# A change to a kernel

A Trainium2 kernel in raw Bass. Each change is traced through the code before it is run; then its result is given, and at the end why.

## The inputs

The reference program's inputs, by name, type and shape:

~~~text
x: float32 [12500, 16]
src: int32 [412500]
dst: int32 [412500]
edge_attr_8: float32 [412500, 8]
edge_weight1: float32 [412500, 1]
L0_gnn_edge_w: float32 [3, 8, 256]
L0_gnn_edge_b: float32 [3, 256]
L0_gnn_root_w: float32 [3, 16, 16]
L0_gnn_root_b: float32 [3, 16]
L0_gnn_bn_gamma: float32 [2, 16]
L0_gnn_bn_beta: float32 [2, 16]
L0_gnn_pred_w: float32 [16, 16]
L0_gnn_pred_b: float32 [16]
L1_gnn_W: float32 [16, 16]
L1_gnn_b: float32 [16]
~~~

## The kernel

This version passes the check below. Parts that the changes do not touch are left out, as marked.

~~~python
import numpy as np
import concourse.bass as bass
from concourse import mybir
from contextlib import ExitStack
F32, BF16, F16, I32 = mybir.dt.float32, mybir.dt.bfloat16, mybir.dt.float16, mybir.dt.int32
F32R = mybir.dt.float32r
ALU = mybir.AluOpType
ACT = mybir.ActivationFunctionType
AX = mybir.AxisListType
P = 128
N, D, EF, E, LAYERS = 12500, 16, 8, 412500, 3
FB = EF + 1
ROW = FB * D
NB = -(-N // P)
NPAD = NB * P
LAST = N - (NB - 1) * P
T = 26
CHUNKS = 124
STREAM = T * CHUNKS
EPAD = P * STREAM
SLOTS = 2
GB = 7
GROUPS = NB // GB
CW = ROW + D
PER_BANK = 512 // CW
TP = 8
TH = 5
HALVES = ((0, TH), (TH, TP))
TG = T - TP
ZONES = 4
NEAR = 25
BANKS = 4
HEAD = 4
W0, W1, W2 = 104, 64, 62
PE_EDGES = TP * P
FAR = 2.0 ** 90
BIG = 1.5e38
LN_EPS = BN_EPS = 1e-5
assert EPAD >= E and E > (P - 1) * STREAM and GROUPS * GB == NB and GROUPS % SLOTS == 0
assert CHUNKS % SLOTS == 0 and CHUNKS <= P and ZONES * NEAR >= NB and TH * D <= P
assert W0 * W1 * W2 == EPAD and STREAM % W2 == 0
class Count:
    def __init__(self, sem):
        self.sem, self.n = sem, 0
def build(nc, io):
    ctx = ExitStack()
    def sb(name, shape, dt=F32):
        return ctx.enter_context(nc.sbuf_tensor(name, shape, dt))
    def sem(name):
        return Count(ctx.enter_context(nc.semaphore(name)))
    def slots(make, name, *a):
        return [make(f"{name}{s}", *a) for s in range(SLOTS)]
    with ctx:
        conv_table = nc.dram_tensor("conv_table", (NPAD, ROW), F32, kind="Internal").ap()
        max_table = nc.dram_tensor("max_table", (NPAD, D), F32, kind="Internal").ap()
        scanned = nc.dram_tensor("scanned", (EPAD, D), F32, kind="Internal").ap()
        key_rows = nc.dram_tensor("key_rows", (CHUNKS, PE_EDGES), F16, kind="Internal").ap()
        near_rows = nc.dram_tensor("near_rows", (CHUNKS, PE_EDGES), F16, kind="Internal").ap()
        conv_rows = conv_table.rearrange("(b p) c -> p b c", p=P)
        scanned_rows = scanned.rearrange("(p t) c -> p (t c)", p=P)
        src = sb("src", [P, STREAM], I32)
        same = sb("same", [P, STREAM], BF16)
        x = sb("x_res", [P, NB, D])
        h = sb("h", [P, NB, D])
        agg = sb("agg", [P, NB, D])
        root = sb("root", [P, NB, D])
        tmp = sb("tmp", [P, NB, D])
        ident = sb("ident", [P, P])
        ones = sb("ones", [P, P])
        lanes = sb("lanes", [P, P])
        real = sb("real", [P, 1])
# ... lines 72 to 98 left out
        G = slots(sb, "gathered", [P, T, ROW])
# ... lines 100 to 102 left out
        parts = [sb(f"part{k}", [P, ZONES * NEAR, D], F32R) for k in range(2)]
        zone_lane = sb("zone_lane", [P, ZONES + 1])
        near_mask = sb("near_mask", [P, NEAR, D], BF16)
        keys = slots(sb, "keys", [P, PE_EDGES], F16)
        nears = slots(sb, "nears", [P, PE_EDGES], F16)
        apart = slots(sb, "apart", [P, PE_EDGES], F16)
        hot_key = slots(sb, "hot_key", [P, ZONES, PE_EDGES], F32R)
        not_near = slots(sb, "not_near", [P, PE_EDGES], BF16)
        xe = slots(sb, "xe", [P, 2 * TH * D])
        xeT = sb("xeT", [TH * D, P])
        dst = G[1][:, :, :].rearrange("p t c -> p (t c)")[:, 0:STREAM].bitcast(I32)
        pe_src, pe_tmp = (t[0:CHUNKS, :, :].rearrange("p b d -> p (b d)")[:, 0:PE_EDGES].bitcast(I32)
                          for t in (agg, tmp))
        hs = slots(sb, "hs", [P, GB * D + 1])
        hT = slots(sb, "hT", [GB * D + 1, P])
        rows = slots(sb, "rows", [P, GB, ROW])
        pT = [ctx.enter_context(nc.psum_tensor(f"pT{s}", [P, 512], F32)) for s in range(SLOTS)]
        pY = [ctx.enter_context(nc.psum_tensor(f"pY{s}", [P, 3, 512], F32)) for s in range(SLOTS)]
        pE = pY[0]
        pG = [b[:, 0:NEAR * D] for b in (pY[0][:, 2, :], pY[1][:, 0, :], pY[1][:, 1, :], pY[1][:, 2, :])]
        s_first = sem("s_first")
        s_in = sem("s_in")
        s_w = sem("s_w")
        s_init = sem("s_init")
        s_free = slots(sem, "s_free")
        s_idx = slots(sem, "s_idx")
        s_run = slots(sem, "s_run")
        s_runfree = slots(sem, "s_runfree")
        s_step = sem("s_step")
        s_found = sem("s_found")
        s_hs = slots(sem, "s_hs")
        s_tr = slots(sem, "s_tr")
        s_hT = slots(sem, "s_hT")
        s_mm = slots(sem, "s_mm")
        s_rows = slots(sem, "s_rows")
        s_rowsfree = slots(sem, "s_rowsfree")
        s_keys = sem("s_keys")
        s_hotk = slots(sem, "s_hotk")
        s_gath = sem("s_gath")
        s_pick = sem("s_pick")
        s_xt = sem("s_xt")
        s_xeT = sem("s_xeT")
        s_prod = sem("s_prod")
        s_rowsG = sem("s_rowsG")
        s_abs = sem("s_abs")
        s_v = sem("s_v")
        s_p = sem("s_p")
        s_a = sem("s_a")
        s_tab = sem("s_tab")
        s_out = sem("s_out")
        tick = {e: sem(f"s_tick_{e}") for e in ("pool", "act", "dve", "pe", "sp")}
        programs = {e: [] for e in ("sync", "gpsimd", "scalar", "vector", "tensor")}
        def on(engine):
            return programs[engine].append
        def gate(eng, who, s, value):
            eng.wait_ge(s.sem, value)
            if who in ("pool", "act", "sp"):
                eng.sem_inc(tick[who].sem, 1)
        def bump(s, n=1):
            s.n += n
            return s.n
        first_loads = [(node_id, io["node_id"]), (row_first, io["row_first"]), (dst, io["dst"]), (x, io["x"]),
                       (ident, io["ident"]), (conv_w, io["conv_w"][0])]
        loads = [(pe_src, io["pe_src"]), (src, io["src"]), (lanes, io["lanes"]),
                 (real, io["real"]), (lin_w, io["lin_w"]), (gamma, io["gamma"]), (beta, io["beta"]),
                 (edge_i, io["borders"]), (zone_lane, io["zone_lane"]), (near_mask, io["near_mask"]),
                 (row_i, io["borders_row"]), (edge_w, io["edge_w"][0])]
        def sync_start(e):
            for lot, s in ((first_loads, s_first), (loads, s_in)):
                for tile, ap in lot:
                    e.dma_start(tile[tuple(slice(None) for _ in tile.shape)], ap).then_inc(s.sem, 16)
        on("sync")(sync_start)
        bump(s_in, 16 * len(loads))
        IN_ALL = s_in.n
        FIRST_ALL = bump(s_first, 16 * len(first_loads))
        def step(e, ins):
            ins.then_inc(s_step.sem, 1)
            s_step.n += 1
            e.wait_ge(s_step.sem, s_step.n)
        def tt(e, out, a, b, op):
            return e.tensor_tensor(out, a, b, op)
        INIT_ALL = 2 + 2 * SLOTS
        zone_f = nears[0][0:CHUNKS, :]
        def vector_start(e):
            e.memset(ones[:, :], 1.0).then_inc(s_init.sem, 1)
            for s in range(SLOTS):
                e.memset(hs[s][:, :], 1.0).then_inc(s_init.sem, 1)
                e.memset(run[s][:, :, :], 0.0).then_inc(s_init.sem, 1)
                e.sem_inc(s_free[s].sem, 1)
                if TP < 2 * TH:
                    e.memset(xe[s][:, TP * D:], 0.0)
                e.memset(parts[s][:, NB:ZONES * NEAR, :].bitcast(F32), 0.0)
            e.memset(carry[:, D:D + 1], 1.0).then_inc(s_init.sem, 1)
            e.wait_ge(s_first.sem, FIRST_ALL)
            e.wait_ge(s_init.sem, INIT_ALL)
        def vector_same(e):
            step(e, e.memset(same[:, 0:1], 0.0))
            e.tensor_tensor(same[:, 1:STREAM], dst[:, 1:STREAM], dst[:, 0:STREAM - 1], ALU.is_equal)
        def vector_masks(e):
# ... lines 202 to 224 left out
            step(e, e.tensor_scalar(pe_tmp, pe_tmp, 7, None, ALU.logical_shift_right))
            step(e, e.tensor_copy(keys[1][0:CHUNKS, :], pe_tmp))
            step(e, e.tensor_scalar(pe_src, pe_src, P - 1, None, ALU.bitwise_and))
            e.scalar_tensor_tensor(keys[0][0:CHUNKS, :], zone_f, float(P), pe_src, ALU.mult,
                                   ALU.add).then_inc(s_v.sem, 1)
        on("vector")(vector_start)
        on("vector")(vector_same)
        def masks_and_keys():
            on("vector")(vector_masks)
            v = bump(s_v)
            def sync_keys(e):
                e.wait_ge(s_v.sem, v)
                for ap, half in ((key_rows, keys[0]), (near_rows, keys[1])):
                    e.dma_start(ap, half[0:CHUNKS, :]).then_inc(s_keys.sem, 16)
                e.wait_ge(s_keys.sem, 32)
            on("sync")(sync_keys)
        def credits(name, engine, counts):
            def f(e):
                for c in counts:
                    e.sem_inc(c.sem, 1)
            on(engine)(f)
            for c in counts:
                c.n = 1
        for c in s_free:
            c.n = 1
        credits("sp", "sync", s_runfree + s_rowsfree)
        credits("pe", "tensor", s_tr + s_mm + [s_prod])
        credits("dve", "vector", [s_pick] * BANKS)
        s_pick.n = BANKS
# ... lines 254 to 258 left out
        def spread(t):
            return t.unsqueeze(2).to_broadcast([P, NB, D])
        def norm_relu():
            a0 = s_a.n
            bump(s_a)
            bump(s_v)
            v0 = s_v.n
            def vec(e):
                step(e, e.tensor_reduce(stat[:, :], x[:, :, :], AX.X, ALU.add))
                step(e, e.tensor_scalar(stat[:, :], stat[:, :], 1.0 / D, None, ALU.mult))
                step(e, tt(e, h[:, :, :], x[:, :, :], spread(stat[:, :]), ALU.subtract))
                step(e, tt(e, tmp[:, :, :], h[:, :, :], h[:, :, :], ALU.mult))
                step(e, e.tensor_reduce(stat2[:, :], tmp[:, :, :], AX.X, ALU.add))
                e.tensor_scalar(stat2[:, :], stat2[:, :], 1.0 / D, LN_EPS, ALU.mult,
                                ALU.add).then_inc(s_v.sem, 1)
                e.wait_ge(s_a.sem, a0 + 1)
                step(e, e.reciprocal(stat2[:, :], stat[:, :]))
                step(e, tt(e, tmp[:, :, :], h[:, :, :], spread(stat2[:, :]), ALU.mult))
                step(e, e.tensor_scalar(h[:, :, :], tmp[:, :, :], 0.0, None, ALU.max))
            on("vector")(vec)
            def act(e):
                e.wait_ge(s_v.sem, v0)
                e.activation(stat[:, :], stat2[:, :], ACT.Sqrt).then_inc(s_a.sem, 1)
            on("scalar")(act)
            publish_h()
        def publish_h():
            bump(s_v)
            on("vector")(lambda e: e.memset(sink[:, :], 0.0).then_inc(s_v.sem, 1))
        def node_product(weights, width, out_fn, store, wait_weights=None):
            v_ready = s_v.n
            b = {k: [c.n for c in cs] for k, cs in
                 dict(hs=s_hs, tr=s_tr, hT=s_hT, mm=s_mm, rows=s_rows, rf=s_rowsfree).items()}
            per_bank = 512 // width if width * GB > 512 else GB
            pieces = [(k, min(per_bank, GB - k)) for k in range(0, GB, per_bank)]
            store_sems = slots(sem, f"s_store{len(programs['sync'])}_") if store else None
            it = GROUPS // SLOTS
            def act_stage(e, i, s):
                hf = h[:, :, :].rearrange("p b d -> p (b d)")
                e.copy(hs[s][:, 0:GB * D], hf[:, bass.ds((i * SLOTS + s) * GB * D, GB * D)]
                       ).then_inc(s_hs[s].sem, 1)
            def act_pair(e, i, more):
                for s in range(SLOTS):
                    gate(e, "act", s_tr[s], i + (b["tr"][s] + 1))
                    if more:
                        act_stage(e, i + 1, s)
                    gate(e, "act", s_mm[s], i + b["mm"][s])
                    e.copy(hT[s][:, :], pT[s][0:GB * D + 1, 0:P]).then_inc(s_hT[s].sem, 1)
            def act(e):
                e.wait_ge(s_v.sem, v_ready)
                for s in range(SLOTS):
                    e.wait_ge(s_tr[s].sem, b["tr"][s])
                    act_stage(e, 0, s)
                with e.Fori(0, it - 1) as i:
                    act_pair(e, i, True)
                act_pair(e, it - 1, False)
            on("scalar")(act)
            def pe_turn(e, i, s):
                gate(e, "pe", s_hs[s], i + (b["hs"][s] + 1))
                e.transpose(pT[s][0:GB * D + 1, 0:P], hs[s][:, :], ident[:, :]).then_inc(s_tr[s].sem, 1)
            def pe_pair(e, i, more):
                for s in range(SLOTS):
                    gate(e, "pe", s_hT[s], i + (b["hT"][s] + 1))
                    if more:
                        pe_turn(e, i + 1, s)
                    gate(e, "pe", s_rows[s], i + b["rows"][s])
                    for n, (k, m) in enumerate(pieces):
                        ins = e.matmul(pY[s][:, n, 0:m * width], hT[s][:, :],
                                       weights[:, k * width:(k + m) * width], start=True, stop=True)
                    ins.then_inc(s_mm[s].sem, 1)
            def pe(e):
                if wait_weights is not None:
                    e.wait_ge(wait_weights[0].sem, wait_weights[1])
                for s in range(SLOTS):
                    pe_turn(e, 0, s)
                with e.Fori(0, it - 1) as i:
                    pe_pair(e, i, True)
                pe_pair(e, it - 1, False)
            on("tensor")(pe)
            def vec(e):
                with e.Fori(0, GROUPS // SLOTS) as i:
                    for s in range(SLOTS):
                        gate(e, "dve", s_mm[s], i + b["mm"][s] + 1)
                        if store:
                            gate(e, "dve", s_rowsfree[s], i + b["rf"][s])
                        for n, (k, m) in enumerate(pieces):
                            ps = pY[s][:, n, 0:m * width].rearrange("p (b c) -> p b c", c=width)
                            ins = out_fn(e, s, ps, i * SLOTS + s, k, m)
                        ins.then_inc(s_rows[s].sem, 1)
            on("vector")(vec)
            if store:
                def sp(e):
                    with e.Fori(0, it) as i:
                        for s in range(SLOTS):
                            gate(e, "sp", s_rows[s], i + b["rows"][s] + 1)
                            e.dma_start(conv_rows[:, bass.ds((i * SLOTS + s) * GB, GB), :],
                                        rows[s][:, :, :]).then_inc(store_sems[s].sem, 16)
                        for s in range(SLOTS):
                            gate(e, "sp", store_sems[s], i * 16 + 16)
                            e.sem_inc(s_rowsfree[s].sem, 1)
                    e.sem_inc(s_tab.sem, 1)
                on("sync")(sp)
                bump(s_tab)
            for cs in (s_hs, s_tr, s_hT, s_mm, s_rows) + ((s_rowsfree,) if store else ()):
                for c in cs:
                    bump(c, it)
        def pool_gather(name, table, width, steps, iters, ready):
            got = slots(sem, f"s_got_{name}")
            b_idx = [c.n for c in s_idx]
            def pool(e):
                for c, v in ready:
                    e.wait_ge(c.sem, v)
                with e.Fori(0, iters) as i:
                    for s in range(SLOTS):
                        gate(e, "pool", s_idx[s], i + (b_idx[s] + 1))
                        for t in range(steps):
                            e.indirect_dma_start(
                                out=G[s][:, t, 0:width], out_offset=None, in_=table[:, :],
                                in_offset=bass.IndirectOffsetOnAxis(ap=idx[s][:, t:t + 1], axis=0)
                            ).then_inc(got[s].sem, 16)
            on("gpsimd")(pool)
            for c in s_free + s_idx:
                bump(c, iters)
            return got
        def node_gather(name, indices, indices_ready, table, width, ready, vec_group):
            b_free = [c.n for c in s_free]
            iters = GROUPS // SLOTS
            def act(e):
                e.wait_ge(s_v.sem, indices_ready)
                with e.Fori(0, iters) as i:
                    for s in range(SLOTS):
                        gate(e, "act", s_free[s], i + b_free[s])
                        e.copy(idx[s][:, 0:GB], indices[:, bass.ds((i * SLOTS + s) * GB, GB)]
                               ).then_inc(s_idx[s].sem, 1)
            on("scalar")(act)
            got = pool_gather(name, table, width, GB, iters, ready)
            def vec(e):
                with e.Fori(0, iters) as i:
                    for s in range(SLOTS):
                        gate(e, "dve", got[s], (i + 1) * (16 * GB))
                        vec_group(e, i, s)
            on("vector")(vec)
        def load_keys(e, keyed, n, s):
            for tile, ap, k in ((keys[s], key_rows, P), (nears[s], near_rows, P)):
                e.dma_start(tile[0:k, :], ap[bass.ds(n, 1), :].to_broadcast([k, PE_EDGES])
                            ).then_inc(keyed[s].sem, 16)
        def hot_zones(e, n, s, zones, b_abs):
            at = n * (2 * ZONES) + (b_abs + zones[0] * 2)
            for k, z in enumerate(zones):
                gate(e, "act", s_abs, at + (k - 1))
                e.activation(apart[k][:, :], keys[s][:, :], ACT.Abs, bias=zone_lane[:, z:z + 1]
                             ).then_inc(s_abs.sem, 1)
            for k, z in enumerate(zones):
                gate(e, "act", s_abs, at + (k + 1))
                e.activation(hot_key[s][:, z, :], apart[k][:, :], ACT.Relu, bias=1.0, scale=-1.0
                             ).then_inc(s_abs.sem, 1)
        def hots_begin(e, keyed, i, s, b_abs):
            gate(e, "act", keyed[s], i * 32 + 32)
            hot_zones(e, i * SLOTS + s, s, (0, 1), b_abs)
        def hots_end(e, i, s, b_abs):
            hot_zones(e, i * SLOTS + s, s, (2, 3), b_abs)
            e.activation(not_near[s][:, :], nears[s][:, :], ACT.Abs,
                         bias=zone_lane[:, ZONES:ZONES + 1], scale=FAR).then_inc(s_hotk[s].sem, 1)
        def first_keys(name):
            keyed = slots(sem, f"s_keyed_{name}")
            b_hotk = [c.n for c in s_hotk]
            def sp(e):
                for s in range(SLOTS):
                    if b_hotk[s]:
                        e.wait_ge(s_hotk[s].sem, b_hotk[s])
                    load_keys(e, keyed, s, s)
                for s in range(SLOTS):
                    e.wait_ge(s_hotk[s].sem, b_hotk[s] + 1)
                    load_keys(e, keyed, SLOTS + s, s)
            on("sync")(sp)
            return keyed
        def first_hots(keyed):
            b_gath, b_abs = s_gath.n, s_abs.n
            def act(e):
                if b_gath:
                    e.wait_ge(s_gath.sem, b_gath)
                for s in range(SLOTS):
                    hots_begin(e, keyed, 0, s, b_abs)
                    hots_end(e, 0, s, b_abs)
            on("scalar")(act)
        def edges(name, table, width, attr_dram, attr_width, ready, is_max, v_parts, keyed):
            iters = CHUNKS // SLOTS
            first, last = (0, 0), (iters - 1, 1)
            b_free, b_run, b_rf, b_hotk = ([c.n for c in cs] for cs in (s_free, s_run, s_runfree, s_hotk))
            b_gath, b_pick, b_xt, b_xeT, b_prod, b_rg, b_abs = (
                c.n for c in (s_gath, s_pick, s_xt, s_xeT, s_prod, s_rowsG, s_abs))
            loaded = slots(sem, f"s_attr_{name}")
            stored = slots(sem, f"s_stored_{name}")
            def after(c):
                i, s = c
                return (i, 1) if s == 0 else (i + 1, 0)
            def number(c):
                return c[0] * SLOTS + c[1]
            def load_attr(e, c):
                i, s = c
                gate(e, "sp", s_free[s], i + b_free[s])
                e.dma_start(attr[s][:, :, 0:attr_width].rearrange("p t f -> p (t f)")
                            if attr_width == EF else attr1[s],
                            attr_dram[:, bass.ds(number(c) * T * attr_width, T * attr_width)]
                            ).then_inc(loaded[s].sem, 16)
            def run_stored(e, i, s):
                gate(e, "sp", stored[s], i * 16 + 16)
                e.sem_inc(s_runfree[s].sem, 1)
            def sp_body(e, c, more_keys, more_attr, before):
                i, s = c
                if more_keys:
                    gate(e, "sp", s_hotk[s], i + (b_hotk[s] + 2))
                    load_keys(e, keyed, number(c) + 2 * SLOTS, s)
                if more_attr:
                    load_attr(e, (i + 1, s))
                gate(e, "sp", s_run[s], i + b_run[s] + 1)
                e.dma_start(scanned_rows[:, bass.ds(number(c) * T * D, T * D)],
                            run[s][:, :, :].rearrange("p t d -> p (t d)")).then_inc(stored[s].sem, 16)
                if before is not None:
                    run_stored(e, *before)
            def sp(e):
                for s in range(SLOTS):
                    load_attr(e, (0, s))
                sp_body(e, (0, 0), True, True, None)
                sp_body(e, (0, 1), True, True, (0, 0))
                with e.Fori(1, iters - 2) as i:
                    sp_body(e, (i, 0), True, True, (i - 1, 1))
                    sp_body(e, (i, 1), True, True, (i, 0))
                sp_body(e, (iters - 2, 0), False, True, (iters - 3, 1))
                sp_body(e, (iters - 2, 1), False, True, (iters - 2, 0))
                sp_body(e, (iters - 1, 0), False, False, (iters - 2, 1))
                sp_body(e, (iters - 1, 1), False, False, (iters - 1, 0))
                run_stored(e, iters - 1, 1)
                e.sem_inc(s_tab.sem, 1)
            on("sync")(sp)
            bump(s_tab)
            def since_bank(j):
                if j >= BANKS:
                    return BANKS
                return TP + j - max(k for k in range(TP) if k % BANKS == j)
            def pe_step(e, c, j):
                i, s = c
                bank = j % BANKS
                gate(e, "pe", s_pick, number(c) * TP + (b_pick + j - since_bank(j) + 1))
                for z in range(ZONES):
                    for k, part in enumerate(parts):
                        e.matmul(pG[bank], hot_key[s][:, z, j * P:(j + 1) * P],
                                 part[:, z * NEAR:(z + 1) * NEAR, :], start=(z == 0 and k == 0), stop=False)
                e.matmul(pG[bank], not_near[s][:, j * P:(j + 1) * P], near_mask[:, :, :],
                         start=False, stop=True).then_inc(s_gath.sem, 1)
            def pe_turn(e, c, half):
                if is_max:
                    return
                a, b = HALVES[half]
                gate(e, "pe", s_pick, number(c) * TP + (b + b_pick))
                e.transpose(pT[0][0:TH * D, 0:P], xe[c[1]][:, a * D:(a + TH) * D], ident[:, :]
                            ).then_inc(s_xt.sem, 1)
            def pe_product(e, c, half):
                if is_max:
                    return
                gate(e, "pe", s_xeT, number(c) * 2 + (half + 1 + b_xeT))
                if not (c is first and half == 0 and b_rg == 0):
                    gate(e, "pe", s_rowsG, number(c) * 2 + (half + b_rg))
                for q, (k, m) in enumerate(pieces_of(half)):
                    ins = e.matmul(pE[:, q, 0:m * ROW], xeT[:, :], edge_w[:, k * ROW:(k + m) * ROW],
                                   start=True, stop=True)
                ins.then_inc(s_prod.sem, 1)
            def pe_hots(e, c):
                gate(e, "pe", s_hotk[c[1]], c[0] + (b_hotk[c[1]] + 1))
            def pe_body(e, c1, c2):
                for j in range(HEAD, HEAD + 2):
                    pe_step(e, c1, j)
                pe_turn(e, c1, 0)
                for j in range(HEAD + 2, TP - 1):
                    pe_step(e, c1, j)
                pe_product(e, c1, 0)
                pe_step(e, c1, TP - 1)
                if c2 is not None:
                    pe_hots(e, c2)
                    for j in range(2):
                        pe_step(e, c2, j)
                pe_turn(e, c1, 1)
                if c2 is not None:
                    for j in range(2, HEAD):
                        pe_step(e, c2, j)
                pe_product(e, c1, 1)
            rows_taken = [c.n for c in s_rows]
            def pe(e):
                e.wait_ge(s_v.sem, v_parts)
                for s in range(SLOTS):
                    e.wait_ge(s_rows[s].sem, rows_taken[s])
                pe_hots(e, first)
                for j in range(HEAD):
                    pe_step(e, first, j)
                pe_body(e, first, (0, 1))
                with e.Fori(0, iters - 1) as i:
                    pe_body(e, (i, 1), (i + 1, 0))
                    pe_body(e, (i + 1, 0), (i + 1, 1))
                pe_body(e, last, None)
            on("tensor")(pe)
            def act_turn(e, c, half):
                if is_max:
                    return
                gate(e, "act", s_xt, number(c) * 2 + (half + 1 + b_xt))
                gate(e, "act", s_prod, number(c) * 2 + (half + b_prod))
                e.copy(xeT[:, :], pT[0][0:TH * D, 0:P]).then_inc(s_xeT.sem, 1)
            def act_rows(e, c, half):
                if is_max:
                    return
                i, s = c
                gate(e, "act", s_free[s], i + b_free[s])
                gate(e, "act", s_prod, number(c) * 2 + (half + 1 + b_prod))
                at = TG + HALVES[half][0]
                for q, (k, m) in enumerate(pieces_of(half)):
                    ins = e.copy(G[s][:, at + k:at + k + m, :],
                                 pE[:, q, 0:m * ROW].rearrange("p (t c) -> p t c", c=ROW))
                ins.then_inc(s_rowsG.sem, 1)
            def act_body(e, c1, c2, c3):
                if c2 is not None:
                    hots_end(e, *c2, b_abs)
                act_turn(e, c1, 0)
                act_rows(e, c1, 0)
                if c3 is not None:
                    gate(e, "act", s_gath, number(c1) * TP + (TP + b_gath))
                    hots_begin(e, keyed, *c3, b_abs)
                act_turn(e, c1, 1)
                act_rows(e, c1, 1)
            def act(e):
                act_body(e, (0, 0), None, (1, 0))
                act_body(e, (0, 1), (1, 0), (1, 1))
                with e.Fori(1, iters - 1) as i:
                    act_body(e, (i, 0), (i, 1), (i + 1, 0))
                    act_body(e, (i, 1), (i + 1, 0), (i + 1, 1))
                act_body(e, (iters - 1, 0), last, None)
                act_body(e, last, None, None)
            on("scalar")(act)
            def pick(e, c, j):
                i, s = c
                gate(e, "dve", s_gath, number(c) * TP + (b_gath + j + 1))
                e.tensor_reduce(xe[s][:, j * D:(j + 1) * D], pG[j % BANKS].rearrange("p (r d) -> p d r", d=D),
                                AX.X, ALU.max).then_inc(s_pick.sem, 1)
            MARKS = 2 if is_max else 4
            base = [0]
            def body(e, c, c1, c2, got):
                i, s = c
                n = number(c)
                marks = [0]
                g = G[s]
                def mark(ins):
                    ins.then_inc(s_step.sem, 1)
                    marks[0] += 1
                    return marks[0]
                def need(k):
                    gate(e, "dve", s_step, n * MARKS + (base[0] + k))
                def next_picks(*js):
                    for j in js:
                        if c1 is not None and j < TP:
                            pick(e, c1, j)
                def head_picks(*js):
                    for j in js:
                        if c2 is not None:
                            pick(e, c2, j)
                def pool_columns_read():
                    if c2 is not None:
                        indices(e, (i + 1, s))
                def all_read():
                    e.sem_inc(s_free[s].sem, 1)
                next_picks(4, 5)
                gate(e, "dve", got[s], i * (16 * TG) + 16 * TG)
                gate(e, "dve", loaded[s], i * 16 + 16)
                if is_max:
                    by = attr1[s].unsqueeze(2).to_broadcast([P, T, D])
                    m_g = mark(tt(e, msg[:, 0:TG, :], g[:, 0:TG, 0:D], by[:, 0:TG, :], ALU.mult))
                    next_picks(6)
                    gate(e, "dve", s_pick, n * TP + (TP + b_pick))
                    m_p = mark(tt(e, msg[:, TG:T, :], xe[s][:, 0:TP * D].rearrange("p (t d) -> p t d", d=D),
                                  by[:, TG:T, :], ALU.mult))
                    need(m_g)
                    pool_columns_read()
                    next_picks(7)
                    need(m_p)
                    all_read()
                    next_picks(8, 9)
                else:
                    def product(a, b):
                        g4 = g[:, a:b, :].rearrange("p t (d f) -> p t d f", f=FB)[:, :, :, 0:EF]
                        return mark(tt(e, g4, g4, attr[s][:, a:b, :].unsqueeze(2).to_broadcast(
                            [P, b - a, D, EF]), ALU.mult))
                    def total(a, b):
                        return mark(e.tensor_reduce(
                            msg[:, a:b, :].rearrange("p t d -> p (t d)"),
                            g[:, a:b, :].rearrange("p t (d f) -> p (t d) f", f=FB), AX.X, ALU.add))
                    m_g = product(0, TG)
                    next_picks(6)
                    gate(e, "dve", s_rowsG, n * 2 + (2 + b_rg))
                    m_p = product(TG, T)
                    next_picks(7)
                    need(m_g)
                    m_tg = total(0, TG)
                    next_picks(8)
                    need(m_tg)
                    pool_columns_read()
                    need(m_p)
                    m_tp = total(TG, T)
                    next_picks(9)
                    need(m_tp)
                    all_read()
                head_picks(0)
                gate(e, "dve", s_runfree[s], i + b_rf[s])
                flags = same[:, bass.ds(n * T, T)]
                for d in range(D):
                    ins = e.tensor_tensor_scan(run[s][:, :, d], flags, msg[:, :, d],
                                               run[1 - s][:, T - 1, d:d + 1],
                                               ALU.add if is_max else ALU.mult,
                                               ALU.max if is_max else ALU.add)
                    if d == D - 1:
                        ins.then_inc(s_run[s].sem, 1)
                    if d % 8 == 7:
                        head_picks(1 + d // 8)
                head_picks(3)
                gate(e, "dve", s_run[s], i + (b_run[s] + 1))
                assert marks[0] == MARKS
            got = pool_gather(name, table, width, TG, iters, ready)
            def indices(e, c):
                i, s = c
                return e.tensor_scalar(idx[s][:, 0:TG], src[:, bass.ds(number(c) * T, TG)],
                                       0.0, None, ALU.add).then_inc(s_idx[s].sem, 1)
            def vec(e):
                base[0] = s_step.n
                for s in range(SLOTS):
                    e.wait_ge(s_free[s].sem, b_free[s])
                    indices(e, (0, s))
                for j in range(TP):
                    pick(e, (0, 0), j)
                for j in range(HEAD):
                    pick(e, (0, 1), j)
                with e.Fori(0, iters - 1) as i:
                    body(e, (i, 0), (i, 1), (i + 1, 0), got)
                    body(e, (i, 1), (i + 1, 0), (i + 1, 1), got)
                body(e, (iters - 1, 0), last, None, got)
                body(e, last, None, None, got)
                s_step.n += MARKS * CHUNKS
            on("vector")(vec)
            for cc in s_run + s_runfree + s_hotk:
                bump(cc, iters)
            bump(s_abs, CHUNKS * ZONES * 2)
            for cc in (s_gath, s_pick):
                bump(cc, CHUNKS * TP)
            if not is_max:
                for cc in (s_xt, s_xeT, s_prod, s_rowsG):
                    bump(cc, 2 * CHUNKS)
        def pieces_of(half):
            m = HALVES[half][1] - HALVES[half][0]
            return [(k, min(3, m - k)) for k in range(0, m, 3)]
        def parts_of_h():
            v = bump(s_v)
            def vec(e):
                step(e, e.tensor_copy(parts[0][:, 0:NB, :], h[:, :, :]))
                step(e, tt(e, tmp[:, :, :], h[:, :, :], parts[0][:, 0:NB, :].bitcast(F32), ALU.subtract))
                e.tensor_copy(parts[1][:, 0:NB, :], tmp[:, :, :]).then_inc(s_v.sem, 1)
            on("vector")(vec)
            return v
        attr1 = [a[:, :, :].rearrange("p t f -> p (t f)")[:, 0:T] for a in attr]
        def hand_over_vec():
            v = bump(s_v)
            on("vector")(lambda e: e.memset(sink[:, :], 0.0).then_inc(s_v.sem, 1))
            return v
        def last_of(e, level, width):
            r = rank[:, level, :]
            step(e, e.tensor_scalar(r, r, -1.0, 0.0, ALU.add, ALU.max))
            if level:
                step(e, e.scalar_tensor_tensor(r, rank[:, level - 1, :], float(width), r, ALU.mult, ALU.add))
        def compare(e, entries, blocks, nodes_of, out, room=0):
            shape = [P, blocks, entries.shape[2]]
            hit = carry_hi[:, :, :].rearrange("p b d -> p (b d)")[:, room:room + blocks * shape[2]].rearrange(
                "p (b w) -> p b w", b=blocks)
            ins = tt(e, hit, entries, nodes_of.unsqueeze(2).to_broadcast(shape), ALU.is_le)
            return ins, lambda: e.tensor_reduce(out, hit, AX.X, ALU.add)
        HALF = NB // 2
        found = [k[:, :, :].rearrange("p t c -> p (t c)").bitcast(I32)[:, 0:HALF * W1] for k in G]
        def look_up_start():
            v = bump(s_v)
            per = NB // GROUPS * 2
            def vec(e):
                for b in range(0, NB, per):
                    first, count = compare(e, row_first[:, :].unsqueeze(1).to_broadcast([P, per, W0]), per,
                                           node_id[:, b:b + per], rank[:, 0, b:b + per])
                    step(e, first)
                    step(e, count())
                last_of(e, 0, None)
                e.tensor_copy(rank_i[:, :], rank[:, 0, :]).then_inc(s_v.sem, 1)
            on("vector")(vec)
            def pool(e):
                e.wait_ge(s_v.sem, v)
                for b in range(NB):
                    e.indirect_dma_start(
                        out=found[b // HALF][:, b % HALF * W1:(b % HALF + 1) * W1], out_offset=None,
                        in_=io["pieces"][:, :],
                        in_offset=bass.IndirectOffsetOnAxis(ap=rank_i[:, b:b + 1], axis=0)
                    ).then_inc(s_found.sem, 16)
            on("gpsimd")(pool)
        def look_up_pieces():
            v = bump(s_v)
            def vec(e):
                e.wait_ge(s_found.sem, 16 * NB)
                per = GB
                for k in range(NB // per):
                    b = k * per
                    rows_k = found[b // HALF].rearrange("p (b w) -> p b w", w=W1)[:, b % HALF:b % HALF + per, :]
                    first, count = compare(e, rows_k, per, node_id[:, b:b + per], rank[:, 1, b:b + per])
                    step(e, first)
                    step(e, count())
                last_of(e, 1, W1)
                e.tensor_copy(rank_i[:, :], rank[:, 1, :]).then_inc(s_v.sem, 1)
            on("vector")(vec)
            return v
        def look_up_edges(pieces_ready):
            def chunk(e, i, s):
                cols = bass.ds((i * SLOTS + s) * GB, GB)
                rows_i = G[s][:, 0:GB, 0:W2].bitcast(I32)
                first, count = compare(e, rows_i, GB, node_id[:, cols], rank[:, 2, cols],
                                       s * GB * W2)
                first.then_inc(s_free[s].sem, 1)
                gate(e, "dve", s_free[s], i + (b_free[s] + 1))
                count()
            b_free = [c.n for c in s_free]
            node_gather("look", rank_i, pieces_ready,
                        io["dst"].rearrange("p (k w) -> (p k) w", w=W2).bitcast(F32), W2, [], chunk)
            v = bump(s_v)
            def vec(e):
                step(e, e.memset(sink[:, :], 0.0))
                last_of(e, 2, W2)
                e.tensor_copy(ends_i[:, :], rank[:, 2, :]).then_inc(s_v.sem, 1)
            on("vector")(vec)
            return v
        def nodes(name, is_max, ends_ready):
            run_last = run[(CHUNKS - 1) % SLOTS]
            run_v = s_run[(CHUNKS - 1) % SLOTS].n
            tab = s_tab.n
            p0, v0 = s_p.n, s_v.n
            bump(s_p, 3)
            bump(s_v, 3)
            def vec_carry(e):
                e.wait_ge(s_run[(CHUNKS - 1) % SLOTS].sem, run_v)
                e.tensor_copy(state[:, :], run_last[:, T - 1, :]).then_inc(s_v.sem, 1)
                e.wait_ge(s_p.sem, p0 + 1)
                step(e, e.memset(state_row[:, 0:1], -BIG if is_max else 0.0))
                if is_max:
                    step(e, tt(e, state_row[:, 1:P], pT[0][0:D, 0:P - 1], row_m[:, 0, 1:P], ALU.mult))
                    step(e, tt(e, state_row[:, 1:P], state_row[:, 1:P], row_m[:, 3, 1:P], ALU.add))
                    step(e, e.tensor_tensor_scan(carry_row[:, :], row_m[:, 4, :], state_row[:, :], -BIG,
                                                 ALU.add, ALU.max))
                else:
                    step(e, tt(e, state_row[:, 1:P], pT[0][0:D, 0:P - 1], row_m[:, 0, 1:P], ALU.mult))
# ... lines 812 to 820 left out
            rows_b = [c.n for c in s_rows]
            def pe(e):
                e.wait_ge(s_v.sem, v0 + 1)
                e.transpose(pT[0][0:D, 0:P], state[:, :], ident[:, :]).then_inc(s_p.sem, 1)
# ... lines 825 to 834 left out
                e.matmul(pY[0][:, 2, 0:NB], head_lo[:, :], head_hi[:, :], start=True, stop=True
                         ).then_inc(s_p.sem, 1)
            on("tensor")(pe)
            def chunk(e, i, s):
                flat = agg[:, :, :].rearrange("p b d -> p (b d)")
                e.tensor_copy(flat[:, bass.ds((i * SLOTS + s) * GB * D, GB * D)].rearrange("p (b d) -> p b d", d=D),
                              G[s][:, 0:GB, 0:D]).then_inc(s_free[s].sem, 1)
            node_gather(name, ends_i, ends_ready, scanned, D, [(s_tab, tab)], chunk)
            taken = [c.n for c in s_free]
            def vec_fix(e):
# ... lines 845 to 850 left out
                if is_max:
# ... lines 852 to 855 left out
                    step(e, tt(e, tmp[:, :, :], tmp[:, :, :], spread(stat[:, :]), ALU.add))
                    step(e, tt(e, agg[:, :, :], agg[:, :, :], tmp[:, :, :], ALU.max))
                else:
                    for k in range(4):
# ... lines 860 to 863 left out
        def batch_norm(layer):
            p0, v0, a0 = s_p.n, s_v.n, s_a.n
            bump(s_p, 2)
            bump(s_v, 3)
            bump(s_a)
            per_feature = "p b d -> p d b"
            def pads_to_zero(e, t):
                step(e, e.tensor_scalar(t[:, NB - 1, :], t[:, NB - 1, :], real[:, 0:1], None, ALU.mult))
            def over_blocks(t):
                return t.unsqueeze(1).to_broadcast([P, NB, D])
            def vec(e):
# ... lines 875 to 892 left out
                step(e, tt(e, tmp[:, :, :], tmp[:, :, :], over_blocks(beta[:, layer, :]), ALU.add))
                step(e, e.tensor_scalar(h[:, :, :], tmp[:, :, :], 0.0, None, ALU.max))
            on("vector")(vec)
            def pe(e):
                for k in range(2):
                    e.wait_ge(s_v.sem, v0 + 1 + k)
                    e.matmul(pT[0][:, 0:D], ones[:, :], bn[:, 0, :], start=True, stop=True
                             ).then_inc(s_p.sem, 1)
            on("tensor")(pe)
            def act(e):
                e.wait_ge(s_v.sem, v0 + 3)
                e.activation(bn[:, 2, :], bn[:, 1, :], ACT.Sqrt).then_inc(s_a.sem, 1)
# ... lines 905 to 909 left out
        for layer in range(LAYERS):
            if layer:
                prod = s_prod.n
                nxt = layer
                def load_w(e, prod=prod, nxt=nxt):
                    e.wait_ge(s_prod.sem, prod)
                    e.dma_start(conv_w[:, :], io["conv_w"][nxt]).then_inc(s_w.sem, 16)
                    e.dma_start(edge_w[:, :], io["edge_w"][nxt]).then_inc(s_w.sem, 16)
                on("sync")(load_w)
                bump(s_w, 32)
            def conv_out(e, s, ps, g, k, m):
                e.tensor_copy(rows[s][:, k:k + m, :], ps[:, :, 0:ROW])
                flat = root[:, :, :].rearrange("p b d -> p (b d)")
                return e.tensor_copy(flat[:, bass.ds(g * (GB * D) + k * D, m * D)].rearrange(
                    "p (b d) -> p b d", d=D), ps[:, :, ROW:CW])
# ... lines 925 to 941 left out
            else:
                def last_relu(e):
                    step(e, tt(e, agg[:, :, :], agg[:, :, :], root[:, :, :], ALU.add))
                    step(e, e.tensor_scalar(h[:, :, :], agg[:, :, :], 0.0, None, ALU.max))
                on("vector")(last_relu)
                publish_h()
        def residual_out(e, s, ps, g, k, m):
            flat = x[:, :, :].rearrange("p b d -> p (b d)")
            there = flat[:, bass.ds(g * (GB * D), GB * D)]
            return e.tensor_tensor(there, there, ps.rearrange("p b c -> p (b c)"), ALU.add)
        node_product(lin_w[:, 0, :], D, residual_out, False)
        all_rows = [c.n for c in s_rows]
        def order_x(e):
            for s in range(SLOTS):
                e.wait_ge(s_rows[s].sem, all_rows[s])
# ... lines 957 to 961 left out
        def store_h(e):
            e.wait_ge(s_v.sem, h_ready)
            e.dma_start(max_table.rearrange("(b p) c -> p b c", p=P), h[:, :, :]).then_inc(max_stored.sem, 16)
        on("sync")(store_h)
        def to_max(e):
            step(e, e.tensor_scalar(same[:, :], same[:, :], BIG, -BIG, ALU.mult, ALU.add))
        on("vector")(to_max)
        edges("max", max_table, D, io["weight"], 1, [(max_stored, 16)], True, v_parts, keyed)
        nodes("end_max", True, ends_ready)
        def take_agg(e):
            step(e, e.tensor_copy(h[:, :, :], agg[:, :, :]))
# ... lines 973 to 976 left out
        def write_out(e):
            for s in range(SLOTS):
                e.wait_ge(s_rows[s].sem, done[s])
            e.dma_start(io["out"], x[:, :, :]).then_inc(s_out.sem, 16)
            e.wait_ge(s_out.sem, 16)
        on("sync")(write_out)
        block = ctx.enter_context(nc.Block())
        def attach(decorate, name):
            @decorate
            def _(e):
                for f in programs[name]:
                    f(e)
# ... lines 989 to 993 left out
def kernel(**inputs):
    import concourse.bacc as _bacc
    from concourse.bass_utils import run_bass_kernel_spmd as _run
    def streams(a, fill):
        a = np.asarray(a).reshape(E, -1)
        out = np.full((EPAD, a.shape[1]), fill, a.dtype)
        out[:E] = a
        return out.reshape(P, -1)
    def diagonal(n, blocks, width, bias):
        out = np.zeros((n * D + 1, n * width), np.float32)
        for b in range(n):
            out[b * D:(b + 1) * D, b * width:(b + 1) * width] = blocks
            out[n * D, b * width:(b + 1) * width] = bias
        return out
    f = {k: np.asarray(v) for k, v in inputs.items()}
# ... lines 1009 to 1027 left out
    arrays = {
# ... lines 1029 to 1038 left out
        "near_mask": -np.eye(P, NEAR, dtype=np.float32).astype(mybir.dt.np(BF16))[:, :, None].repeat(D, 2),
        "pe_src": streams(f["src"], 0).reshape(P, CHUNKS, T)[:, :, TG:].transpose(1, 2, 0).reshape(
            CHUNKS, PE_EDGES),
        "lanes": np.broadcast_to(order.astype(np.float32), (P, P)),
        "real": (order < LAST).astype(np.float32)[:, None],
# ... lines 1044 to 1051 left out
    io = {k[3:]: nc.dram_tensor(k, v.shape, mybir.dt.from_np(v.dtype), kind="ExternalInput").ap()
          for k, v in arrays.items()}
    io["out"] = nc.dram_tensor("out", (P, NB, D), F32, kind="ExternalOutput").ap()
    build(nc, io)
    got = _run(nc, [arrays], core_ids=[0]).results[0]["out"]
    return np.asarray(got).transpose(1, 0, 2).reshape(NPAD, D)[:N]
~~~

## The check

Each version is built for the chip and then run in the instruction-level simulator with its race detector on. The run must end, and the outputs must be finite and agree with the reference within bounds. A version can fail by a data race, a semaphore race, a deadlock, NaN or inf, wrong values, a read of memory that it has not written, or a refusal by the build. The simulator fills memory that was never written with NaN and refuses most reads of bytes that still belong to an earlier tile.

## Change 1, to the kernel above

~~~diff
--- before.py
+++ after.py
@@ -23,7 +23,7 @@
 GROUPS = NB // GB
 CW = ROW + D
 PER_BANK = 512 // CW
-TP = 8
+TP = 7
 TH = 5
 HALVES = ((0, TH), (TH, TP))
 TG = T - TP
@@ -524,21 +524,29 @@
                 ins.then_inc(s_prod.sem, 1)
             def pe_hots(e, c):
                 gate(e, "pe", s_hotk[c[1]], c[0] + (b_hotk[c[1]] + 1))
+            def pe_pace(e, c, k):
+                gathers = max(1, k * TG // TP)
+                gate(e, "pe", got[c[1]], c[0] * (16 * TG) + 16 * gathers)
             def pe_body(e, c1, c2):
                 for j in range(HEAD, HEAD + 2):
+                    pe_pace(e, c1, j - HEAD)
                     pe_step(e, c1, j)
                 pe_turn(e, c1, 0)
                 for j in range(HEAD + 2, TP - 1):
+                    pe_pace(e, c1, j - HEAD)
                     pe_step(e, c1, j)
                 pe_product(e, c1, 0)
+                pe_pace(e, c1, TP - 1 - HEAD)
                 pe_step(e, c1, TP - 1)
                 if c2 is not None:
                     pe_hots(e, c2)
                     for j in range(2):
+                        pe_pace(e, c1, TP - HEAD + j)
                         pe_step(e, c2, j)
                 pe_turn(e, c1, 1)
                 if c2 is not None:
                     for j in range(2, HEAD):
+                        pe_pace(e, c1, TP - HEAD + j)
                         pe_step(e, c2, j)
                 pe_product(e, c1, 1)
             rows_taken = [c.n for c in s_rows]
~~~

### Trace

1. Hunks in order.
   - `TP = 8` becomes 7, which changes TG (18 to 19), HALVES to ((0,5),(5,7)), PE_EDGES (1024 to 896), the `s_pick`/`s_gath` counts, the `xe` columns and the `got` totals.
   - `pe_pace` is new: a tensor-engine wait on `got[c[1]]`. Five call sites in `pe_body` place it before gather-matmul steps.

2. Shapes. Host `pe_src` takes `[:, :, TG:]`, 7 columns × 128 = 896 = PE_EDGES. `agg` and `tmp` give 98·16 = 1568 columns per partition, above 896. `xe` has 160 columns; picks write 0:112 and the start memset writes `TP * D:` = 112:160, so the second transpose (80:160) reads only written bytes. `pieces_of(0)` = (0,3),(3,2); `pieces_of(1)` = (0,2). The widest piece is 3·144 = 432 fp32, within one bank. `act_rows` writes G columns 19:24 and 24:26, and Pool writes 0:19, so they are disjoint and cover 26. Buffers shrink.

3. Bank reuse with seven steps. Do banks still get a correct wait? `since_bank` gives j=0: 7+0-4=3; j=1: 3; j=2: 3; j=3: 7; j=4..6: 4. For chunk 1, j=0, global step 7, the wait is 7+4-3+1=9: four credits plus five picks, so pick 4, the last reader of bank 0, is done. For j=3, step 10, the value is 8: four picks, covering pick 3, the last reader of bank 3. Chunk 0, j=3 asks 1, met by credits, and no earlier step of that edges call used the bank. The pass ends by bumping 124·7 = 868, matching the picks. The bank reuse holds.

4. Step coverage. `pe_body` issues 4,5, then an empty `range(6, 6)`, then 6, then the next chunk's 0..3. DVE picks 4,5, then 6, with 7,8,9 filtered by `j < TP`, then 0..3. Both sides use the same order. `pe_turn` half 0 waits for five picks and half 1 for seven, as the columns need.

5. Is `got` bound? `pe` is only appended to a program and runs at attach, after `got = pool_gather(...)`. The closure resolves.

6. Can the pace deadlock? `pe_body(n)` waits for gathers of n, whose indices DVE issues before its picks for n=0,1, and otherwise in `body(n-2)`. That point needs total(0,TG) of n-2, `s_rowsG` of n-2 and step 6 of n-1. PE supplies these in `pe_body(n-2)` and `pe_body(n-1)`, both before `pe_body(n)`. Paces in front of the next chunk's steps name c1, not c2. No printed cycle appears.

7. Pace values. `max(1, k * 19 // 7)` for k=0..6 gives 1,2,5,8,10,13,16. For i=0 the waits are 16,32,80,128,160,208,256; for i=30 the base is 9120, first wait 9136; for i=61 the base is 18544 and the last chunk uses k=0,1,2: 18560, 18576, 18624. None is a multiple of 304, the count that DVE waits for.

8. Which increments meet these values? Pool does one `s_idx` gate, then issues 19 `indirect_dma_start`, each `.then_inc(got[s].sem, 16)`, with no wait between them. All 19 may be in flight on one semaphore. The Trainium skill's DMA bandwidth and descriptors page says that two DMAs through the same engine are not ordered and that, with a shared semaphore, a later DMA's early engine completions can fill an earlier one's count. Value 16 can thus be met by a mixture of several gathers, and 80 need not mean the first five.

9. Does something else order them? DVE's `gate(e, "dve", got[s], i * (16 * TG) + 16 * TG)` is at a full total, and `indices(e, (i + 1, s))` comes after it, so the next 19 increments cannot mix with it. That reasoning fails for a partial value inside one batch.

10. Does PE use the gathered data behind the pace? Its matmul steps read `hot_key`, `parts`, `not_near` and `near_mask`, guarded by `s_hotk` and `s_v`, and write banks guarded by `s_pick`; its transposes and products read `xe`, `ident`, `xeT` and `edge_w`. So no data race or wrong value follows; the ambiguity concerns only the wait itself, which a race check on semaphores still sees.

11. The TP arithmetic holds in every printed place, and the pace closes no cycle. The remaining fault is the partial wait on a semaphore shared by 19 unordered gathers, first met at `pe_body(first)` with value 16. A semaphore race is the forecast; the doubt is whether the detector treats gathers of one Pool queue as completing in order, in which case the version would pass.

Verdict before the run: it fails with a semaphore race (chance of passing: 32 in 100).

### Result

The version failed with a semaphore race.

~~~text
SemaphoreRace: PE (I-5907) waits for semaphore $154 s_got_conv00 >= 16, which can be met by Pool (I-1195) (incremented it to 16) and also by Pool (I-1237) (incremented it to 240): on hardware the wait may pass after either.
~~~

## Trying a fix

Steps 8 and 11 found it: PE's `s_got_conv00 >= 16` can be met by Pool's I-1195 or by I-1237, which makes it 240. Each pace needs its own group of gathers with a full count; DVE must wait for every group before reissuing indices.

~~~diff
--- before.py
+++ after.py
@@ -28,4 +28,6 @@
 HALVES = ((0, TH), (TH, TP))
 TG = T - TP
+PACED = [max(1, k * TG // TP) for k in range(TP)]
+PACE_SIZE = [b - a for a, b in zip([0] + PACED, PACED)]
 ZONES = 4
 NEAR = 25
@@ -146,4 +148,5 @@
         s_rowsG = sem("s_rowsG")
         s_abs = sem("s_abs")
+        s_pace = [slots(sem, f"s_pace{k}_") for k in range(TP)]
         s_v = sem("s_v")
         s_p = sem("s_p")
@@ -362,5 +365,5 @@
                 for c in cs:
                     bump(c, it)
-        def pool_gather(name, table, width, steps, iters, ready):
+        def pool_gather(name, table, width, steps, iters, ready, paced=False):
             got = slots(sem, f"s_got_{name}")
             b_idx = [c.n for c in s_idx]
@@ -372,8 +375,11 @@
                         gate(e, "pool", s_idx[s], i + (b_idx[s] + 1))
                         for t in range(steps):
+                            to = got[s]
+                            if paced and t < PACED[-1]:
+                                to = s_pace[sum(t >= n for n in PACED)][s]
                             e.indirect_dma_start(
                                 out=G[s][:, t, 0:width], out_offset=None, in_=table[:, :],
                                 in_offset=bass.IndirectOffsetOnAxis(ap=idx[s][:, t:t + 1], axis=0)
-                            ).then_inc(got[s].sem, 16)
+                            ).then_inc(to.sem, 16)
             on("gpsimd")(pool)
             for c in s_free + s_idx:
@@ -447,4 +453,5 @@
             b_gath, b_pick, b_xt, b_xeT, b_prod, b_rg, b_abs = (
                 c.n for c in (s_gath, s_pick, s_xt, s_xeT, s_prod, s_rowsG, s_abs))
+            b_pace = [[c.n for c in pair] for pair in s_pace]
             loaded = slots(sem, f"s_attr_{name}")
             stored = slots(sem, f"s_stored_{name}")
@@ -525,7 +532,7 @@
             def pe_hots(e, c):
                 gate(e, "pe", s_hotk[c[1]], c[0] + (b_hotk[c[1]] + 1))
-            def pe_pace(e, c, k):
-                gathers = max(1, k * TG // TP)
-                gate(e, "pe", got[c[1]], c[0] * (16 * TG) + 16 * gathers)
+            def pe_pace(e, c, k, who="pe"):
+                m = 16 * PACE_SIZE[k]
+                gate(e, who, s_pace[k][c[1]], c[0] * m + (m + b_pace[k][c[1]]))
             def pe_body(e, c1, c2):
                 for j in range(HEAD, HEAD + 2):
@@ -632,5 +639,8 @@
                     e.sem_inc(s_free[s].sem, 1)
                 next_picks(4, 5)
-                gate(e, "dve", got[s], i * (16 * TG) + 16 * TG)
+                for k in range(TP):
+                    pe_pace(e, c, k, "dve")
+                rest = 16 * (TG - PACED[-1])
+                gate(e, "dve", got[s], i * rest + rest)
                 gate(e, "dve", loaded[s], i * 16 + 16)
                 if is_max:
@@ -686,5 +696,5 @@
                 gate(e, "dve", s_run[s], i + (b_run[s] + 1))
                 assert marks[0] == MARKS
-            got = pool_gather(name, table, width, TG, iters, ready)
+            got = pool_gather(name, table, width, TG, iters, ready, True)
             def indices(e, c):
                 i, s = c
@@ -710,4 +720,7 @@
                 bump(cc, iters)
             bump(s_abs, CHUNKS * ZONES * 2)
+            for pair, m in zip(s_pace, PACE_SIZE):
+                for cc in pair:
+                    bump(cc, iters * 16 * m)
             for cc in (s_gath, s_pick):
                 bump(cc, CHUNKS * TP)
~~~

Groups of 1, 1, 3, 3, 2, 3 and 3 gathers plus 3 left on `got` make 19, and every wait is now a full group total. DVE waits for all eight before the next indices, so later increments follow the counted ones. New risks are 14 more semaphores, shared over the `edges` calls, the carried bases, and a later fault that the first race hid; these seem modest. Chance of passing: 82 in 100.

The patched version passed the check.

The run confirms that the full group counts close the race in every `edges` call and that the shared `s_pace` bases carry over; the calls for the layers stand in left-out lines, and the patched version was not run on a chip. The patch cures the fault and keeps the pace at landed gathers. It replaces the one `dve` gate on gathers in `body` by eight. "Each pace needs its own group" is too strong: in-order counts of issued gathers could also pace PE, though not by landed gathers.

## Why change 1 failed

The Trainium skill's page on DMA bandwidth and descriptors gives the rule: a wait on a semaphore shared by several DMAs in flight cannot name one of them. Before the change, the wait in `edges` was for `i * (16 * TG) + 16 * TG` alone. That total needs every gather, and it stands before `indices(e, (i + 1, s))` starts the next batch.
On a chip the early pass would only shift timing (not run): PE reads nothing the gathers write, and its operands have their own gates.

The trace in hindsight. The forecast was right, and by the right cause. Step 8 decided it, and steps 7 and 11 named the first value and its place. The result settles the doubt in step 11: for a partial count on a semaphore that they share, the checker does not treat gathers of one Pool queue as completing in order. Step 10 holds: no data hangs on the pace, so the fault was in the wait alone. Step 6's absence of a cycle is supported for the repaired pace only by the patched version's pass.

To carry over. When several DMAs increment one semaphore, check for each wait on it whether every increment that the wait does not count is ordered after the wait or after the increments that it counts. A total that needs all the DMAs in flight, with the next batch held back, meets this; a partial count meets it only if the remaining DMAs are held back in the same way. This applies even if the wait is there just for pacing.
